# A change to a kernel

A Trainium2 kernel in raw Bass. Each change is traced through the code before it is run; then its result is given, and at the end why.

## The reference

~~~python
import numpy as np
import jax
import jax.numpy as jnp
def _softmax(x, axis=-1):
    return jax.nn.softmax(x, axis=axis)
def _gelu(x):
    return jax.nn.gelu(x, approximate=True)
def _silu(x):
    return jax.nn.silu(x)
def _sigmoid(x):
    return jax.nn.sigmoid(x)
def _layernorm(x, axis=-1, eps=1e-05):
    m = jnp.mean(x, axis=axis, keepdims=True)
    v = jnp.var(x, axis=axis, keepdims=True)
    return (x - m) / jnp.sqrt(v + eps)
def _scatter_add(tgt, idx, src, axis=0):
    return tgt.at[idx].add(src)
def _segment_sum(src, seg, n):
    return jax.ops.segment_sum(src, seg, n)
kernel_name = 'mk_adj_resnorm_d1_adj_r2_bf5a75'
def setup_inputs(seed: int=0):
    np.random.seed(seed)
    _w = jnp.asarray
    def _rec_inputs():
        import jax
        import jax.numpy as jnp
        _gk = jax.random.key(seed)
        x = -0.0002928 + 1 * jax.random.normal(jax.random.fold_in(_gk, 1), (8, 1024, 128), jnp.float32)
        _a = jax.random.bernoulli(jax.random.fold_in(_gk, 2), 0.0078125, (8, 1024, 1024))
        _a = jnp.logical_or(_a, jnp.swapaxes(_a, -1, -2))
        _a = jnp.logical_or(_a, jnp.eye(1024, dtype=bool))
        adj = _a.astype(jnp.int32)
        return (x, adj)
    x, adj = _rec_inputs()
    def _L0_gnn_setup():
        import jax, jax.numpy as jnp
        import numpy as np
        B, N, D_IN, D_OUT, R = (8, 1024, 128, 128, 4)
        key = jax.random.key(seed)
        k1, k2, k3, k4 = jax.random.split(key, 4)
        x = jax.random.normal(k1, (B, N, D_IN), dtype=jnp.float32)
        adj = jnp.zeros((1,), dtype=jnp.float32)
        relation = jax.random.randint(k2, (B, N, N), 0, R + 1, dtype=jnp.int32)
        weight = jax.random.normal(k3, (R, D_IN, D_OUT), dtype=jnp.float32) * 0.05
        bias = jax.random.normal(k4, (D_OUT,), dtype=jnp.float32) * 0.05
        return {'x': x, 'adj': adj, 'relation': relation, 'weight': weight, 'bias': bias}
    _L0_gnn_all = _L0_gnn_setup()
    _L0_gnn_in = {k: v for k, v in _L0_gnn_all.items() if k in ('adj', 'weight', 'bias')}
    del _L0_gnn_all
    return {'x': x, 'adj': adj, 'L0_gnn_adj': _L0_gnn_in['adj'], 'L0_gnn_weight': _L0_gnn_in['weight'], 'L0_gnn_bias': _L0_gnn_in['bias']}
def reference(x, adj, L0_gnn_adj, L0_gnn_weight, L0_gnn_bias):
    import jax
    import jax.numpy as jnp
    def _L0_gnn_ref(x, adj, relation, weight, bias):
        import jax, jax.numpy as jnp
        import numpy as np
        B, N, D_IN, D_OUT, R = (8, 1024, 128, 128, 4)
        rel_ids = jnp.arange(1, weight.shape[0] + 1, dtype=relation.dtype)
        masks = (relation[None] == rel_ids[:, None, None, None]).astype(x.dtype)
        h = jnp.einsum('rbnm,bmd->rbnd', masks, x)
        y = jnp.einsum('rbnd,rdo->bno', h, weight)
        return y + bias
    x = _layernorm(x + _L0_gnn_ref(x, L0_gnn_adj, adj, L0_gnn_weight, L0_gnn_bias), axis=-1)
    return x
_drawn_inputs = setup_inputs
def setup_inputs(seed=0):
    import zlib
    import numpy as np
    out = dict(_drawn_inputs(seed))
    spreads = {}
    factors = {'L0_gnn_bias': 2.706}
    for name, (base, spread) in spreads.items():
        noise = np.random.default_rng([zlib.crc32(name.encode()), seed]).standard_normal(out[name].shape)
        drawn = base * np.exp(spread * noise) if base else spread * noise
        out[name] = jnp.asarray(drawn.astype(out[name].dtype))
    for name, factor in factors.items():
        out[name] = (out[name] * factor).astype(out[name].dtype)
    return out
~~~

## The kernel

This version passes the check below.

~~~python
from contextlib import ExitStack
import concourse.bass as bass
from concourse import mybir
P = 128
FP32 = mybir.dt.float32
BF16 = mybir.dt.bfloat16
FP16 = mybir.dt.float16
INT32 = mybir.dt.int32
UINT16 = mybir.dt.uint16
ALU = mybir.AluOpType
ACT = mybir.ActivationFunctionType
AX = mybir.AxisListType
EPS = 1e-5
LEAST = 2.0 ** -3
MOST = 2.0 ** 15
class Group:
    def __init__(self, b, first, count, index, place):
        self.b, self.first, self.count, self.index, self.place = b, first, count, index, place
        self.bank = index % 2
        self.units = range(first, first + count)
        self.us = slice(first, first + count)
        self.cols = slice(first * P, (first + count) * P)
class Rows:
    def __init__(self, b, first, count, index):
        self.b, self.first, self.count, self.index = b, first, count, index
        self.units = range(first, first + count)
        self.us = slice(first, first + count)
def adj_resnorm_kernel(nc, x, adj, weight, bias, out):
    B, N, D = x.shape
    R = weight.shape[0]
    J = N // P
    EARLY = 2
    HALF = J // 2
    PAIRS = J // 2
    GU = 4
    T_BANKS = 4
    ADJ_SLOTS = 3
    assert J == 8 and R > 1 and B >= 4 and D == P
    def step(b):
        return J if b < EARLY else 2
    def rows_of(tensor, b, first, count):
        S = step(b)
        view = tensor[b].rearrange("(k p s) d -> p k s d", p=P, s=S)
        k, s = divmod(first, S)
        if count >= S:
            return view[:, k:k + count // S, :, :]
        return view[:, k, s:s + count, :]
    def units_of(tile, b, first, count):
        part = tile[:, first:first + count, :]
        return part.rearrange("p (k s) d -> p k s d", s=step(b)) if count >= step(b) else part
    def split(b):
        if b == 0:
            return [(0, 1), (1, 1), (2, 2), (4, 2), (6, 2)]
        if b == 1:
            return [(0, 2), (2, 2), (4, 2), (6, 2)]
        return [(0, 4), (4, 2), (6, 1), (7, 1)] if b == B - 1 else [(0, 4), (4, 4)]
    groups = []
    for b in range(B):
        for place, (first, count) in enumerate(split(b)):
            groups.append(Group(b, first, count, len(groups), place))
    sets = [Rows(b, 0, J, b) for b in range(B - 1)] + [Rows(B - 1, 0, 4, B - 1), Rows(B - 1, 4, 4, B)]
    LAST = len(groups) - 4
    def last_group_of(b):
        return max(g.index for g in groups if g.b == b)
    def group_of(b, u):
        return [g.index for g in groups if g.b == b and u in g.units][0]
    def ends_batch(g):
        return g.index == last_group_of(g.b)
    def coming_after(g):
        return range(GU, J) if g.index == LAST else groups[g.index + 1].units
    def unit_no(b, u):
        return J * b + u
    def pair_no(b, k):
        return PAIRS * b + k
    def alone(b, u):
        return b == 0 or (b == 1 and u < 2)
    def loads_of(b, k):
        return 16 * len([c for c in range(b % ADJ_SLOTS, b + 1, ADJ_SLOTS) if not alone(c, 2 * k)])
    def pairs_checked_by(g):
        first = [1, 2, 2, 3, 4, 5, 6, 7, 8, 11, 13]
        if g.index < len(first):
            return first[g.index]
        return min(PAIRS * (g.b + 1) + (2 if ends_batch(g) else 0), PAIRS * B)
    ctx = ExitStack()
    with ctx:
        def sb(name, shape, dt):
            return ctx.enter_context(nc.sbuf_tensor(name, shape, dt))
        def pb(name, shape, dt):
            return ctx.enter_context(nc.psum_tensor(name, shape, dt))
        def sem(name):
            return ctx.enter_context(nc.semaphore(name))
        ident = sb("ident", [P, P], BF16)
        ones = sb("ones", [P, 1], FP32)
        row_of_ones = sb("row_of_ones", [1, P], FP32)
        bias_row = sb("bias_row", [1, D], FP32)
        minus = sb("minus", [P, 1], FP32)
        eps = sb("eps", [P, 1], FP32)
        bias_sb = sb("bias_sb", [P, D], FP32)
        w_sb = sb("w_sb", [P, R, D], FP32)
        adj_sb = sb("adj_sb", [P, ADJ_SLOTS, J, N], INT32)
        junk = sb("junk", [P, 2, 2, N], BF16)
        mask_t = sb("mask_t", [P, 2, J, N], BF16)
        x_sb = sb("x_sb", [P, B, J, D], FP32)
        x_hi = sb("x_hi", [P, 2, J, D], FP16)
        x_lo = sb("x_lo", [P, 2, J, D], FP16)
        row_max = sb("row_max", [P, B, J], FP32)
        h_all = sb("h_all", [P, R, GU * P], FP32)
        rows = x_sb
        stats = sb("stats", [P, J, 6], FP32)
        moments = sb("moments", [P, B, J, 2], FP32)
        std = sb("std", [P, J], FP32)
        first_guess = sb("first_guess", [P, J], FP32)
        once, twice = (sb(name, [P, J], FP32) for name in ("once", "twice"))
        sixteenth, product, better, minus_mean = (sb(name, [P, J], FP32) for name in
                                                  ("sixteenth", "product", "better", "minus_mean"))
        rstd = sb("rstd", [P, B, J], FP32)
        shift = sb("shift", [P, B, J], FP32)
        squares = sb("squares", [P, B * PAIRS], FP32)
        odd = sb("odd", [P, 3], FP32)
        high = sb("high", [P, 1], FP32)
        worst = sb("worst", [P, 1], FP32)
        found = sb("found", [P, 1], FP32)
        again = sb("again", [1, 1], INT32)
        ids_t = [pb(f"ids_t{n}", [P, J, P], BF16) for n in range(T_BANKS)]
        h_ps = [pb(f"h_ps{n}", [P, GU * P], FP32) for n in range(2)]
        y_ps = pb("y_ps", [P, GU, D], FP32)
        small = pb("small", [P, 4, J], FP32)
        guess, square, whole, inverse = (small[:, n, :] for n in range(4))
        mean, variance = moments[:, :, :, 0], moments[:, :, :, 1]
        def y_of(g):
            if g.index <= LAST:
                return y_ps
            return ids_t[g.index - LAST][:, :, :].bitcast(FP32).rearrange("p j q -> p (j q)").rearrange("p (n d) -> p n d", d=D)
        s_w = sem("weights_loaded")
        s_bias = sem("bias_loaded")
        s_spread = sem("bias_spread")
        s_biased = sem("bias_ready")
        s_unit = [[sem(f"unit_loaded{b}{u}") if alone(b, u) else None for u in range(J)] for b in range(EARLY)]
        s_x = [sem(f"x_loaded{b}") for b in range(B)]
        s_adj = [[sem(f"adj_loaded{slot}{k}") for k in range(PAIRS)] for slot in range(ADJ_SLOTS)]
        s_out = sem("rows_stored")
        s_last = sem("last_rows_stored")
        s_zero = sem("ident_zeroed")
        s_ident = sem("ident_ready")
        s_const = sem("constants_ready")
        s_still = sem("zeros_ready")
        s_tr = sem("units_transposed")
        s_mask = sem("units_masked")
        s_check = sem("pairs_checked")
        s_hi0, s_lo0 = sem("half_of_first_hi_ready"), sem("half_of_first_lo_ready")
        s_hi = sem("hi_ready")
        s_lo = sem("lo_ready")
        s_rm = sem("row_maxima_ready")
        s_xb = sem("xb_ready")
        s_prod = sem("groups_multiplied")
        s_h = sem("h_copied")
        s_y = sem("groups_projected")
        s_sum = sem("groups_summed")
        s_var = sem("variances_ready")
        s_std = sem("std_ready")
        s_guess = sem("guess_ready")
        s_rstd = sem("rstd_ready")
        s_rstd_last = sem("last_rstd_ready")
        s_norm = sem("rows_normalised")
        s_aside = sem("last_rows_normalised_by_act")
        s_done = sem("last_rows_normalised_by_dve")
        s_found = sem("found_ready")
        s_count = sem("count_ready")
        s_again = sem("again_ready")
        s_entered = sem("second_pass_entered")
        g_w = sem("g_weights_loaded")
        g_x = sem("g_x_loaded")
        g_adj = [sem(f"g_adj_loaded{n}") for n in range(PAIRS)]
        g_out, g_batch = sem("g_rows_stored"), sem("g_batches_stored")
        g_hi, g_rest, g_mid, g_lo, g_xb = (sem(f"g_{n}_ready") for n in ("hi", "rest", "mid", "lo", "xb"))
        g_cast, g_tr, g_mask = sem("g_units_cast"), sem("g_units_transposed"), sem("g_units_masked")
        g_prod, g_h, g_y = sem("g_products_done"), sem("g_h_copied"), sem("g_projected")
        g_sum, g_stats, g_var = sem("g_summed"), sem("g_stats"), sem("g_var")
        g_std, g_norm = sem("g_std"), sem("g_normalised")
        g_root = [sem(f"g_root{n}") for n in range(4)]
        NG = 2
        ids = adj_sb[:, 1, 0:4, :].bitcast(BF16).rearrange("p a (c j q) -> p (a c) j q", j=J, q=P)
        xb = adj_sb[:, 2, 0:2, :].bitcast(FP32).rearrange("p t (j d) -> p t j d", d=D)
        parts = [x_hi[:, 0].bitcast(BF16), x_hi[:, 1].bitcast(BF16), x_lo[:, 0].bitcast(BF16)]
        rest = xb[:, 1]
        masks = mask_t[:, 0]
        S = J
        x_v, adj_v, out_v = (t.rearrange("b (p s) d -> b p s d", s=S) for t in (x, adj, out))
        def halves(t, n):
            return t[..., n * GU * P:(n + 1) * GU * P]
        def wait_for_stores(engine):
            engine.wait_ge(s_out, 16 * (B - 1))
            engine.wait_ge(s_last, 16 * len(sets[B - 1:]))
        def wait_for_rstd(engine, r):
            engine.wait_ge(s_rstd_last if r.index == B else s_rstd, 1 if r.index == B else r.index + 1)
        def second_pass(engine, program):
            engine.wait_ge(s_again, 1)
            with engine.If(engine.value_load(again[0:1, 0:1], min_val=0, max_val=P) > 0):
                engine.drain()
                wait_for_stores(engine)
                engine.sem_inc(s_entered, 1)
                engine.wait_ge(s_entered, 5)
                program(engine)
        def second_sp(sp):
            sp.dma_start(w_sb[:, 1:R, :], weight[1:R].rearrange("r d o -> d r o")).then_inc(g_w, 16)
            with sp.Fori(0, B) as b:
                sp.dma_start(x_sb[:, 0], x_v[b]).then_inc(g_x, 16)
                for k in range(PAIRS):
                    sp.dma_start(adj_sb[:, 0, 2 * k:2 * k + 2, :], adj_v[b, :, 2 * k:2 * k + 2, :]).then_inc(g_adj[k], 16)
                for g in range(NG):
                    sp.wait_ge(g_norm, NG * b + g + 1)
                    sp.dma_start(out_v[b, :, g * GU:(g + 1) * GU, :], rows[:, 1, g * GU:(g + 1) * GU, :]).then_inc(g_out, 16)
                sp.wait_ge(g_out, 16 * NG * (b + 1))
                sp.sem_inc(g_batch, 1)
        def second_pool(pool):
            with pool.Fori(0, B) as b:
                pool.wait_ge(g_x, 16 * (b + 1))
                nc.gpsimd.tensor_tensor(xb[:, 0], x_sb[:, 0],
                                        bias_sb[:, :].unsqueeze(1).to_broadcast([P, J, D]),
                                        ALU.add).then_inc(g_xb, 1)
        def second_act(act):
            with act.Fori(0, B) as b:
                for u in range(J):
                    act.wait_ge(g_adj[u // 2], 16 * (b + 1))
                    nc.scalar.activation(ids[:, u].rearrange("p (k s) q -> p k s q", s=S),
                                         adj_sb[:, 0, u, :].rearrange("p (k q s) -> p k s q", q=P, s=S),
                                         ACT.Relu).then_inc(g_cast, 1)
                act.wait_ge(g_x, 16 * (b + 1))
                nc.scalar.activation(parts[0], x_sb[:, 0], ACT.Copy).then_inc(g_hi, 1)
                for g in range(NG):
                    for r in range(R):
                        done = R * (NG * b + g) + r
                        act.wait_ge(g_prod, done + 1)
                        nc.scalar.activation(h_all[:, r, :], h_ps[r % 2][:, :], ACT.Copy).then_inc(g_h, 1)
                    act.wait_ge(g_var, NG * b + g + 1)
                    us = slice(g * GU, (g + 1) * GU)
                    nc.scalar.activation(std[:, us], variance[:, 0, us], ACT.Sqrt, scale=0.25,
                                         bias=eps[:, 0:1]).then_inc(g_std, 1)
        def second_pe(pe):
            pe.wait_ge(g_w, 16)
            with pe.Fori(0, B) as b:
                for g in range(NG):
                    for n in range(GU):
                        pe.wait_ge(g_cast, J * b + GU * g + n + 1)
                        if g:
                            pe.wait_ge(g_mask, R * GU * (NG * b + g))
                        for j in range(J):
                            last = nc.tensor.transpose(ids_t[n][:, j, :], ids[:, g * GU + n, j, :], ident[:, :])
                        last.then_inc(g_tr, 1)
                    pe.wait_ge(g_hi, b + 1)
                    pe.wait_ge(g_lo, b + 1)
                    for r in range(R):
                        done = R * (NG * b + g) + r
                        pe.wait_ge(g_mask, GU * (done + 1))
                        if r >= 2:
                            pe.wait_ge(g_h, done - 1)
                        for j in range(J):
                            for n, part in enumerate(parts):
                                last = nc.tensor.matmul(
                                    h_ps[r % 2][:, :], part[:, j, :], halves(masks[:, j, :], r % 2),
                                    start=(j == 0 and n == 0), stop=(j == J - 1 and n == len(parts) - 1))
                        last.then_inc(g_prod, 1)
                    pe.wait_ge(g_h, R * (NG * b + g + 1))
                    for n in range(GU):
                        for r in range(R):
                            last = nc.tensor.matmul(y_ps[:, n, :], h_all[:, r, n * P:(n + 1) * P],
                                                    w_sb[:, r, :], start=(r == 0), stop=(r == R - 1))
                    last.then_inc(g_y, 1)
        def second_dve(dve):
            with dve.Fori(0, B) as b:
                dve.wait_ge(g_hi, b + 1)
                nc.vector.tensor_tensor(rest, x_sb[:, 0], parts[0], ALU.subtract).then_inc(g_rest, 1)
                dve.wait_ge(g_rest, b + 1)
                nc.vector.tensor_copy(parts[1], rest).then_inc(g_mid, 1)
                dve.wait_ge(g_mid, b + 1)
                nc.vector.tensor_tensor(parts[2], rest, parts[1], ALU.subtract).then_inc(g_lo, 1)
                for g in range(NG):
                    us = slice(g * GU, (g + 1) * GU)
                    for r in range(R):
                        if r >= 2:
                            dve.wait_ge(g_prod, R * (NG * b + g) + r - 1)
                        for n in range(GU):
                            dve.wait_ge(g_tr, J * b + GU * g + n + 1)
                            at = (r % 2 * GU + n) * P
                            nc.vector.tensor_scalar(masks[:, :, at:at + P], ids_t[n][:, :, :], float(r + 1),
                                                    None, ALU.is_equal).then_inc(g_mask, 1)
                    dve.wait_ge(g_xb, b + 1)
                    dve.wait_ge(g_y, NG * b + g + 1)
                    nc.vector.tensor_tensor(rows[:, 1, us, :], y_ps[:, :, :], xb[:, 0, us, :], ALU.add).then_inc(g_sum, 1)
                    dve.wait_ge(g_sum, NG * b + g + 1)
                    for u in range(g * GU, (g + 1) * GU):
                        last = nc.vector.bn_stats(stats[:, u, :], rows[:, 1, u, :])
                    last.then_inc(g_stats, 1)
                    dve.wait_ge(g_stats, NG * b + g + 1)
                    nc.vector.memset(square[:, us], 0.0)
                    for u in range(g * GU, (g + 1) * GU):
                        last = nc.vector.bn_aggr(moments[:, 0, u, :], stats[:, u, :])
                    last.then_inc(g_var, 1)
                    dve.wait_ge(g_std, NG * b + g + 1)
                    nc.vector.reciprocal(guess[:, us], std[:, us]).then_inc(g_root[0], 1)
                    dve.wait_ge(g_root[0], NG * b + g + 1)
                    nc.vector.scalar_tensor_tensor(out=square[:, us], in0=variance[:, 0, us], scalar=EPS,
                                                   in1=guess[:, us], op0=ALU.add, op1=ALU.mult).then_inc(g_root[1], 1)
                    dve.wait_ge(g_root[1], NG * b + g + 1)
                    nc.vector.scalar_tensor_tensor(out=whole[:, us], in0=square[:, us], scalar=0.25,
                                                   in1=std[:, us], op0=ALU.mult, op1=ALU.add).then_inc(g_root[2], 1)
                    dve.wait_ge(g_root[2], NG * b + g + 1)
                    nc.vector.reciprocal(rstd[:, 0, us], whole[:, us]).then_inc(g_root[3], 1)
                    dve.wait_ge(g_root[3], NG * b + g + 1)
                    for u in range(g * GU, (g + 1) * GU):
                        last = nc.vector.tensor_scalar(rows[:, 1, u, :], rows[:, 1, u, :], mean[:, 0, u:u + 1],
                                                       rstd[:, 0, u:u + 1], ALU.subtract, ALU.mult)
                    last.then_inc(g_norm, 1)
        block = ctx.enter_context(nc.Block(no_gpsimd_drain=True))
        @block.sync
        def _(sp):
            def load_x(b):
                sp.dma_start(units_of(x_sb[:, b], b, 0, J), rows_of(x, b, 0, J)).then_inc(s_x[b], 16)
            def load_unit(b, u):
                sp.dma_start(adj_sb[:, b, u:u + 1, :], rows_of(adj, b, u, 1)).then_inc(s_unit[b][u], 16)
            def load_adj(b, k):
                slot = b % ADJ_SLOTS
                if b >= ADJ_SLOTS:
                    sp.wait_ge(s_tr, unit_no(b - ADJ_SLOTS, 2 * k + 1) + 1)
                    sp.wait_ge(s_check, pair_no(b - ADJ_SLOTS, k) + 1)
                sp.dma_start(units_of(adj_sb[:, slot], b, 2 * k, 2), rows_of(adj, b, 2 * k, 2)).then_inc(s_adj[slot][k], 16)
            def store(r, signal):
                sp.dma_start(rows_of(out, r.b, r.first, r.count),
                             units_of(rows[:, r.b], r.b, r.first, r.count)).then_inc(signal, 16)
            load_unit(0, 0)
            load_unit(0, 1)
            sp.dma_start(w_sb[:, 0, :], weight[0]).then_inc(s_w, 16)
            for u in range(2, J):
                load_unit(0, u)
            load_unit(1, 0)
            load_x(1)
            load_unit(1, 1)
            for k in range(1, PAIRS):
                load_adj(1, k)
            load_x(2)
            for b in range(EARLY, B):
                for k in range(PAIRS):
                    load_adj(b, k)
                if b + 1 < B:
                    load_x(b + 1)
            for r in sets:
                sp.wait_ge(s_norm, r.index + 1)
                if r.index >= B - 2:
                    sp.wait_ge(s_aside, r.index - (B - 3))
                if r.index == B:
                    sp.wait_ge(s_done, 1)
                store(r, s_last if r.index > B - 2 else s_out)
            second_pass(sp, second_sp)
            wait_for_stores(sp)
        @block.gpsimd
        def _(pool):
            nc.gpsimd.memset(ident[:, :], 0.0).then_inc(s_zero, 1)
            pool.wait_ge(s_zero, 1)
            nc.gpsimd.affine_select(out=ident[:, :], in_=ident[:, :], compare_op=ALU.not_equal, fill=1.0,
                                    base=0, pattern=[[-1, P]], channel_multiplier=1).then_inc(s_ident, 1)
            def split_lo(b):
                pool.wait_ge(s_hi, b + 1)
                if b >= 2:
                    pool.wait_ge(s_prod, last_group_of(b - 2) + 1)
                nc.gpsimd.tensor_tensor(x_lo[:, b % 2], x_sb[:, b], x_hi[:, b % 2],
                                        ALU.subtract).then_inc(s_lo, 1)
            def add_bias(b):
                pool.wait_ge(s_lo, b + 1)
                nc.gpsimd.tensor_tensor(x_sb[:, b], x_sb[:, b],
                                        bias_sb[:, :].unsqueeze(1).to_broadcast([P, J, D]),
                                        ALU.add).then_inc(s_xb, 1)
            s_six, s_gg, s_vgg, s_better, s_root = (sem(n) for n in ("sixteenth_ready", "first_product", "second_product",
                                                                     "factor_ready", "pool_root_ready"))
            def roots(r):
                slot = r.b
                pool.wait_ge(s_var, r.index + 1)
                nc.gpsimd.tensor_scalar(sixteenth[:, r.us], variance[:, slot, r.us], EPS, -1.0 / 16.0,
                                        ALU.add, ALU.mult)
                nc.gpsimd.tensor_scalar(minus_mean[:, r.us], mean[:, slot, r.us], -1.0, None, ALU.mult).then_inc(s_six, 1)
                pool.wait_ge(s_six, r.index + 1)
                pool.wait_ge(s_guess, r.index + 1)
                nc.gpsimd.tensor_tensor(product[:, r.us], sixteenth[:, r.us], first_guess[:, r.us],
                                        ALU.mult).then_inc(s_gg, 1)
                pool.wait_ge(s_gg, r.index + 1)
                nc.gpsimd.tensor_tensor(better[:, r.us], product[:, r.us], first_guess[:, r.us],
                                        ALU.mult).then_inc(s_vgg, 1)
                pool.wait_ge(s_vgg, r.index + 1)
                nc.gpsimd.tensor_scalar(product[:, r.us], better[:, r.us], 0.75, None, ALU.add).then_inc(s_better, 1)
                pool.wait_ge(s_better, r.index + 1)
                nc.gpsimd.tensor_tensor(rstd[:, slot, r.us], product[:, r.us], first_guess[:, r.us],
                                        ALU.mult).then_inc(s_root, 1)
                pool.wait_ge(s_root, r.index + 1)
                nc.gpsimd.tensor_tensor(shift[:, slot, r.us], minus_mean[:, r.us], rstd[:, slot, r.us],
                                        ALU.mult).then_inc(s_rstd, 1)
            def normalise(r, units):
                wait_for_rstd(pool, r)
                slot = r.b
                for u in units:
                    last = nc.gpsimd.tensor_scalar(rows[:, slot, u, :], rows[:, slot, u, :], rstd[:, slot, u:u + 1],
                                                   shift[:, slot, u:u + 1], ALU.mult, ALU.add)
                last.then_inc(s_norm, 1)
            pool.wait_ge(s_biased, 1)
            add_bias(0)
            for b in range(B - 1):
                split_lo(b + 1)
                if b >= 1:
                    roots(sets[b - 1])
                    normalise(sets[b - 1], sets[b - 1].units)
                add_bias(b + 1)
            full, ra, rb = sets[B - 2:]
            roots(full)
            normalise(full, full.units[:4])
            roots(ra)
            normalise(ra, ra.units[:2])
            normalise(rb, rb.units[:1])
            second_pass(pool, second_pool)
        @block.scalar
        def _(act):
            def check(b, k):
                slot = b % ADJ_SLOTS
                at = pair_no(b, k)
                if alone(b, 2 * k):
                    act.wait_ge(s_unit[b][2 * k], 16)
                    act.wait_ge(s_unit[b][2 * k + 1], 16)
                else:
                    act.wait_ge(s_adj[slot][k], loads_of(b, k))
                if at >= 2:
                    act.wait_ge(s_check, at - 1)
                nc.scalar.activation(junk[:, at % 2], adj_sb[:, slot, 2 * k:2 * k + 2, :], ACT.Square,
                                     scale=2.0, bias=minus[:, 0:1],
                                     accum_out=squares[:, at:at + 1]).then_inc(s_check, 1)
            def split_hi(b, js, signal):
                act.wait_ge(s_x[b], 16)
                if b >= 2:
                    act.wait_ge(s_prod, last_group_of(b - 2) + 1)
                    act.wait_ge(s_rm, b - 1)
                nc.scalar.activation(x_hi[:, b % 2, js], x_sb[:, b, js], ACT.Copy).then_inc(signal, 1)
            def copy_h(g):
                act.wait_ge(s_prod, g.index + 1)
                nc.scalar.activation(h_all[:, g.bank, 0:g.count * P], h_ps[g.bank][:, 0:g.count * P], ACT.Copy).then_inc(s_h, 1)
            def root(r):
                act.wait_ge(s_var, r.index + 1)
                nc.scalar.activation(std[:, r.us], variance[:, r.b, r.us], ACT.Sqrt, scale=0.25,
                                     bias=eps[:, 0:1]).then_inc(s_std, 1)
            def normalise(r, units):
                wait_for_rstd(act, r)
                for u in units:
                    last = nc.scalar.activation(rows[:, r.b, u, :], rows[:, r.b, u, :], ACT.Identity,
                                                bias=shift[:, r.b, u:u + 1], scale=rstd[:, r.b, u:u + 1])
                return last
            act.dma_start(units_of(x_sb[:, 0], 0, 0, J), rows_of(x, 0, 0, J)).then_inc(s_x[0], 16)
            act.dma_start(bias_row[:, :], bias.rearrange("(a d) -> a d", a=1)).then_inc(s_bias, 16)
            act.preload_act_table(ACT.Sqrt)
            split_hi(0, slice(0, HALF), s_hi0)
            split_hi(0, slice(HALF, J), s_hi)
            act.wait_ge(s_spread, 1)
            nc.scalar.activation(bias_sb[:, :], y_ps[:, 0, :], ACT.Copy).then_inc(s_biased, 1)
            act.wait_ge(s_const, 1)
            check(0, 0)
            for g in groups[1:LAST]:
                b = g.b
                copy_h(groups[g.index - 1])
                if ends_batch(g):
                    split_hi(b + 1, slice(0, J), s_hi)
                todo = range(pairs_checked_by(groups[g.index - 1]), pairs_checked_by(g))
                for n, at in enumerate(todo):
                    check(at // PAIRS, at % PAIRS)
                    q = groups[g.index - 2] if g.index >= 2 else None
                    if n == 0 and q and ends_batch(q):
                        root(sets[q.b])
            a, c, e, d = groups[LAST:]
            copy_h(groups[LAST - 1])
            for at in range(pairs_checked_by(groups[LAST - 1]), pairs_checked_by(a)):
                check(a.b, at % PAIRS)
            copy_h(a)
            full, ra, rb = sets[B - 2:]
            root(full)
            copy_h(c)
            normalise(full, full.units[4:5])
            copy_h(e)
            root(ra)
            normalise(full, full.units[5:7])
            copy_h(d)
            normalise(full, full.units[7:]).then_inc(s_aside, 1)
            root(rb)
            normalise(ra, ra.units[2:]).then_inc(s_aside, 1)
            normalise(rb, rb.units[1:2]).then_inc(s_aside, 1)
            second_pass(act, second_act)
        @block.tensor
        def _(pe):
            def transpose_unit(b, u):
                slot = b % ADJ_SLOTS
                if alone(b, u):
                    pe.wait_ge(s_unit[b][u], 16)
                elif u % 2 == 0:
                    pe.wait_ge(s_adj[slot][u // 2], loads_of(b, u // 2))
                bank = ids_t[u % T_BANKS]
                if unit_no(b, u) >= T_BANKS:
                    pe.wait_ge(s_mask, unit_no(b, u) - T_BANKS + 1)
                words = adj_sb[:, slot, u, :].bitcast(BF16).rearrange("p (k q s t) -> p k s t q", q=P, s=step(b), t=2)
                for j in range(J):
                    last = nc.tensor.transpose(bank[:, j, :], words[:, j // step(b), j % step(b), 0, :], ident[:, :])
                last.then_inc(s_tr, 1)
            def products(g, n, of):
                todo = [(j, part) for part in (x_hi, x_lo) for j in range(J)]
                lo, hi = len(todo) * n // of, len(todo) * (n + 1) // of
                if n == 0:
                    pe.wait_ge(s_mask, unit_no(g.b, g.units[-1]) + 1)
                    if g.index:
                        pe.wait_ge(s_hi, g.b + 1)
                    if g.index >= 2:
                        pe.wait_ge(s_h, g.index - 1)
                if lo <= J < hi and g.index:
                    pe.wait_ge(s_lo, g.b + 1)
                for j, part in todo[lo:hi]:
                    if g.index == 0 and j % HALF == 0:
                        pe.wait_ge(((s_hi0, s_hi) if part is x_hi else (s_lo0, s_lo))[j // HALF], 1)
                    last = nc.tensor.matmul(h_ps[g.bank][:, 0:g.count * P], part[:, g.b % 2, j, :],
                                            mask_t[:, g.b % 2, j, g.cols], start=(j == 0 and part is x_hi),
                                            stop=(j == J - 1 and part is x_lo))
                if hi == len(todo):
                    last.then_inc(s_prod, 1)
            def project(g):
                pe.wait_ge(s_h, g.index + 1)
                if g.index == 0:
                    pe.wait_ge(s_w, 16)
                    pe.wait_ge(s_biased, 1)
                elif g.index <= LAST:
                    pe.wait_ge(s_sum, g.index)
                for n in range(g.count):
                    last = nc.tensor.matmul(y_of(g)[:, n, :], h_all[:, g.bank, n * P:(n + 1) * P], w_sb[:, 0, :],
                                            start=True, stop=True)
                last.then_inc(s_y, 1)
            def idle_turns(n):
                for _ in range(n):
                    nc.tensor.matmul(h_ps[1][:, :], mask_t[:, 1, 0, 0:P], mask_t[:, 1, 0, 0:GU * P], start=True, stop=True)
            pe.wait_ge(s_still, 1)
            idle_turns(9)
            pe.wait_ge(s_ident, 1)
            transpose_unit(0, 0)
            pe.wait_ge(s_const, 1)
            pe.wait_ge(s_bias, 16)
            nc.tensor.matmul(y_ps[:, 0, :], row_of_ones[:, :], bias_row[:, :], start=True, stop=True).then_inc(s_spread, 1)
            idle_turns(2)
            g = groups[0]
            products(g, 0, 2)
            transpose_unit(0, 1)
            products(g, 1, 2)
            g = groups[1]
            products(g, 0, 2)
            transpose_unit(0, 2)
            project(groups[0])
            products(g, 1, 2)
            transpose_unit(0, 3)
            for g in groups[2:LAST + 1]:
                coming = coming_after(g)
                for n, u in enumerate(coming):
                    transpose_unit(groups[g.index + 1].b, u)
                    if n == (len(coming) - 1 if g.index < LAST else 1):
                        project(groups[g.index - 1])
                    products(g, n, len(coming))
            a, c, e, d = groups[LAST:]
            products(c, 0, 2)
            project(a)
            products(c, 1, 2)
            products(e, 0, 1)
            project(c)
            products(d, 0, 1)
            project(e)
            pe.wait_ge(s_found, 1)
            nc.tensor.matmul(ids_t[0][0:1, 0, 0:2].bitcast(FP32), found[:, :], ones[:, :],
                             start=True, stop=True).then_inc(s_count, 1)
            project(d)
            second_pass(pe, second_pe)
        @block.vector
        def _(dve):
            s_odd, s_high = (sem(n) for n in ("odd_ready", "high_ready"))
            s_st = sem("stats_ready")
            s_worst = sem("worst_ready")
            s_n = [sem(f"root{n}") for n in range(4)]
            def row_maxima(b):
                dve.wait_ge(s_hi, b + 1)
                nc.vector.tensor_reduce(row_max[:, b, :], x_hi[:, b % 2], AX.X, ALU.max,
                                        apply_absolute_value=True).then_inc(s_rm, 1)
            def mask_unit(b, u):
                dve.wait_ge(s_tr, unit_no(b, u) + 1)
                if b >= 2:
                    dve.wait_ge(s_prod, group_of(b - 2, u) + 1)
                nc.vector.tensor_scalar(mask_t[:, b % 2, :, u * P:(u + 1) * P], ids_t[u % T_BANKS][:, :, :].bitcast(UINT16),
                                        1.0, None, ALU.mult).then_inc(s_mask, 1)
            def sum_rows(g):
                dve.wait_ge(s_y, g.index + 1)
                dve.wait_ge(s_xb, g.b + 1)
                nc.vector.tensor_tensor(rows[:, g.b, g.us, :], y_of(g)[:, 0:g.count, :],
                                        x_sb[:, g.b, g.us, :], ALU.add).then_inc(s_sum, 1)
            def statistics(g):
                dve.wait_ge(s_sum, g.index + 1)
                for u in g.units:
                    last = nc.vector.bn_stats(stats[:, u, :], rows[:, g.b, u, :])
                last.then_inc(s_st, 1)
            def combine(r, g, units):
                dve.wait_ge(s_st, g.index + 1)
                for u in units:
                    last = nc.vector.bn_aggr(moments[:, r.b, u, :], stats[:, u, :])
                if units[-1] == r.units[-1]:
                    last.then_inc(s_var, 1)
            def offer_guess(r):
                dve.wait_ge(s_std, r.index + 1)
                if r.index:
                    dve.wait_ge(s_rstd, r.index)
                nc.vector.reciprocal(first_guess[:, r.us], std[:, r.us]).then_inc(s_guess, 1)
            def invert(r):
                dve.wait_ge(s_std, r.index + 1)
                nc.vector.reciprocal(guess[:, r.us], std[:, r.us]).then_inc(s_n[0], 1)
            def times_guess(r):
                dve.wait_ge(s_n[0], 1)
                nc.vector.scalar_tensor_tensor(out=once[:, r.us], in0=variance[:, r.b, r.us], scalar=EPS,
                                               in1=guess[:, r.us], op0=ALU.add, op1=ALU.mult).then_inc(s_n[1], 1)
            def times_guess_again(r):
                dve.wait_ge(s_n[1], 1)
                nc.vector.scalar_tensor_tensor(out=twice[:, r.us], in0=once[:, r.us], scalar=-1.0 / 16.0,
                                               in1=guess[:, r.us], op0=ALU.mult, op1=ALU.mult).then_inc(s_n[2], 1)
            def better_guess(r):
                dve.wait_ge(s_n[2], 1)
                nc.vector.scalar_tensor_tensor(out=rstd[:, r.b, r.us], in0=twice[:, r.us], scalar=0.75,
                                               in1=guess[:, r.us], op0=ALU.add, op1=ALU.mult).then_inc(s_n[3], 1)
            def shift_rows(r):
                dve.wait_ge(s_n[3], 1)
                nc.vector.scalar_tensor_tensor(out=shift[:, r.b, r.us], in0=mean[:, r.b, r.us], scalar=-1.0,
                                               in1=rstd[:, r.b, r.us], op0=ALU.mult, op1=ALU.mult).then_inc(s_rstd_last, 1)
            def normalise(r, units):
                wait_for_rstd(dve, r)
                slot = r.b
                for u in units:
                    last = nc.vector.tensor_scalar(rows[:, slot, u, :], rows[:, slot, u, :], mean[:, slot, u:u + 1],
                                                   rstd[:, slot, u:u + 1], ALU.subtract, ALU.mult)
                last.then_inc(s_done, 1)
            def split_lo(b, js, hi, lo):
                dve.wait_ge(hi, 1)
                nc.vector.tensor_tensor(x_lo[:, b % 2, js], x_sb[:, b, js], x_hi[:, b % 2, js],
                                        ALU.subtract).then_inc(lo, 1)
            def find_far():
                dve.wait_ge(s_rm, B)
                nc.vector.tensor_reduce(odd[:, 0:1], row_max[:, :, :], AX.XY, ALU.max).then_inc(s_odd, 1)
                nc.vector.tensor_reduce(odd[:, 1:2], row_max[:, :, :], AX.XY, ALU.min).then_inc(s_odd, 1)
                dve.wait_ge(s_odd, 2)
                nc.vector.tensor_scalar(high[:, :], odd[:, 0:1], MOST, None, ALU.is_ge).then_inc(s_high, 1)
                dve.wait_ge(s_high, 1)
                nc.vector.scalar_tensor_tensor(out=worst[:, :], in0=odd[:, 1:2], scalar=LEAST, in1=high[:, :],
                                               op0=ALU.is_lt, op1=ALU.max).then_inc(s_worst, 1)
            def find():
                dve.wait_ge(s_check, B * PAIRS)
                nc.vector.tensor_reduce(odd[:, 2:3], squares[:, :], AX.X, ALU.max).then_inc(s_odd, 1)
                dve.wait_ge(s_odd, 3)
                dve.wait_ge(s_worst, 1)
                nc.vector.scalar_tensor_tensor(out=found[:, :], in0=odd[:, 2:3], scalar=2.0 * N + 4.0, in1=worst[:, :],
                                               op0=ALU.is_gt, op1=ALU.max).then_inc(s_found, 1)
            nc.vector.memset(mask_t[:, 1, 0, 0:GU * P], 0.0).then_inc(s_still, 1)
            nc.vector.memset(eps[:, :], EPS / 4.0)
            nc.vector.memset(ones[:, :], 1.0)
            nc.vector.memset(row_of_ones[:, :], 1.0)
            nc.vector.memset(minus[:, :], -1.0).then_inc(s_const, 1)
            mask_unit(0, 0)
            split_lo(0, slice(0, HALF), s_hi0, s_lo0)
            split_lo(0, slice(HALF, J), s_hi, s_lo)
            for g in groups[:LAST]:
                n = groups[g.index + 1]
                q = groups[g.index - 2] if g.index >= 2 else None
                r = sets[q.b] if q and ends_batch(q) else None
                if q:
                    sum_rows(q)
                mask_unit(n.b, n.units[0])
                if q:
                    statistics(q)
                if g.place == (3 if g.b == 0 else 0):
                    row_maxima(g.b)
                if n.count > 1:
                    mask_unit(n.b, n.units[1])
                if r:
                    combine(r, q, r.units)
                if n.count == GU:
                    mask_unit(n.b, n.units[2])
                if n.count == GU:
                    mask_unit(n.b, n.units[3])
                if r:
                    offer_guess(r)
            last, a, c, e, d = groups[LAST - 1:]
            r, ra, rb = sets[B - 2:]
            q = groups[LAST - 2]
            sum_rows(q)
            mask_unit(a.b, GU)
            statistics(q)
            row_maxima(a.b)
            mask_unit(a.b, GU + 1)
            sum_rows(last)
            statistics(last)
            mask_unit(a.b, GU + 2)
            combine(r, last, r.units)
            mask_unit(a.b, GU + 3)
            find_far()
            find()
            offer_guess(r)
            sum_rows(a)
            statistics(a)
            combine(ra, a, ra.units)
            sum_rows(c)
            offer_guess(ra)
            statistics(c)
            combine(rb, c, c.units)
            for g in (e, d):
                sum_rows(g)
                statistics(g)
            combine(rb, d, range(J - 2, J))
            dve.wait_ge(s_count, 1)
            nc.vector.tensor_copy(again[:, :], ids_t[0][0:1, 0, 0:2].bitcast(FP32)).then_inc(s_again, 1)
            for part in (invert, times_guess, times_guess_again, better_guess, shift_rows):
                part(rb)
            normalise(rb, rb.units[2:])
            second_pass(dve, second_dve)
def kernel(x, adj, L0_gnn_adj, L0_gnn_weight, L0_gnn_bias):
    import numpy as np
    import concourse.bacc as bacc
    from concourse.bass_utils import run_bass_kernel_spmd
    nc = bacc.Bacc("TRN2", target_bir_lowering=False, num_devices=1)
    arrays = {"x": np.ascontiguousarray(x), "adj": np.ascontiguousarray(adj),
              "weight": np.ascontiguousarray(L0_gnn_weight), "bias": np.ascontiguousarray(L0_gnn_bias)}
    args = [nc.dram_tensor(name, a.shape, mybir.dt.from_np(a.dtype), kind="ExternalInput").ap()
            for name, a in arrays.items()]
    out = nc.dram_tensor("out", arrays["x"].shape, FP32, kind="ExternalOutput").ap()
    adj_resnorm_kernel(nc, *args, out)
    return run_bass_kernel_spmd(nc, [arrays], core_ids=[0]).results[0]["out"]
~~~

## The check

Each version is built for the chip and then run in the instruction-level simulator with its race detector on. The run must end, and the outputs must be finite and agree with the reference within bounds. A version can fail by a data race, a semaphore race, a deadlock, NaN or inf, wrong values, a read of memory that it has not written, or a refusal by the build. The simulator fills memory that was never written with NaN and refuses most reads of bytes that still belong to an earlier tile.

## Change 1, to the kernel above

~~~diff
--- before.py
+++ after.py
@@ -37,7 +37,7 @@
     ADJ_SLOTS = 3
     assert J == 8 and R > 1 and B >= 4 and D == P
     def step(b):
-        return J if b < EARLY else 2
+        return (HALF, J)[b] if b < EARLY else 2
     def rows_of(tensor, b, first, count):
         S = step(b)
         view = tensor[b].rearrange("(k p s) d -> p k s d", p=P, s=S)
@@ -136,6 +136,9 @@
         s_spread = sem("bias_spread")
         s_biased = sem("bias_ready")
         s_unit = [[sem(f"unit_loaded{b}{u}") if alone(b, u) else None for u in range(J)] for b in range(EARLY)]
+        s_u0 = [sem(f"half_of_first_unit_loaded{n}") for n in range(2)]
+        s_x0 = [sem(f"half_of_first_x_loaded{n}") for n in range(2)]
+        s_tr0, s_mask0 = sem("half_of_first_unit_transposed"), sem("half_of_first_unit_masked")
         s_x = [sem(f"x_loaded{b}") for b in range(B)]
         s_adj = [[sem(f"adj_loaded{slot}{k}") for k in range(PAIRS)] for slot in range(ADJ_SLOTS)]
         s_out = sem("rows_stored")
@@ -327,7 +330,9 @@
             def store(r, signal):
                 sp.dma_start(rows_of(out, r.b, r.first, r.count),
                              units_of(rows[:, r.b], r.b, r.first, r.count)).then_inc(signal, 16)
-            load_unit(0, 0)
+            for n in range(2):
+                cols = slice(n * N // 2, (n + 1) * N // 2)
+                sp.dma_start(adj_sb[:, 0, 0:1, cols], rows_of(adj, 0, 0, 1)[:, :, cols]).then_inc(s_u0[n], 16)
             load_unit(0, 1)
             sp.dma_start(w_sb[:, 0, :], weight[0]).then_inc(s_w, 16)
             for u in range(2, J):
@@ -419,8 +424,12 @@
             def check(b, k):
                 slot = b % ADJ_SLOTS
                 at = pair_no(b, k)
+                if b == 0 and k == 0:
+                    act.wait_ge(s_u0[0], 16)
+                    act.wait_ge(s_u0[1], 16)
+                elif alone(b, 2 * k):
+                    act.wait_ge(s_unit[b][2 * k], 16)
                 if alone(b, 2 * k):
-                    act.wait_ge(s_unit[b][2 * k], 16)
                     act.wait_ge(s_unit[b][2 * k + 1], 16)
                 else:
                     act.wait_ge(s_adj[slot][k], loads_of(b, k))
@@ -429,8 +438,8 @@
                 nc.scalar.activation(junk[:, at % 2], adj_sb[:, slot, 2 * k:2 * k + 2, :], ACT.Square,
                                      scale=2.0, bias=minus[:, 0:1],
                                      accum_out=squares[:, at:at + 1]).then_inc(s_check, 1)
-            def split_hi(b, js, signal):
-                act.wait_ge(s_x[b], 16)
+            def split_hi(b, js, loaded, signal):
+                act.wait_ge(loaded, 16)
                 if b >= 2:
                     act.wait_ge(s_prod, last_group_of(b - 2) + 1)
                     act.wait_ge(s_rm, b - 1)
@@ -448,11 +457,12 @@
                     last = nc.scalar.activation(rows[:, r.b, u, :], rows[:, r.b, u, :], ACT.Identity,
                                                 bias=shift[:, r.b, u:u + 1], scale=rstd[:, r.b, u:u + 1])
                 return last
-            act.dma_start(units_of(x_sb[:, 0], 0, 0, J), rows_of(x, 0, 0, J)).then_inc(s_x[0], 16)
+            for n in range(2):
+                act.dma_start(units_of(x_sb[:, 0], 0, n * HALF, HALF), rows_of(x, 0, n * HALF, HALF)).then_inc(s_x0[n], 16)
             act.dma_start(bias_row[:, :], bias.rearrange("(a d) -> a d", a=1)).then_inc(s_bias, 16)
             act.preload_act_table(ACT.Sqrt)
-            split_hi(0, slice(0, HALF), s_hi0)
-            split_hi(0, slice(HALF, J), s_hi)
+            split_hi(0, slice(0, HALF), s_x0[0], s_hi0)
+            split_hi(0, slice(HALF, J), s_x0[1], s_hi)
             act.wait_ge(s_spread, 1)
             nc.scalar.activation(bias_sb[:, :], y_ps[:, 0, :], ACT.Copy).then_inc(s_biased, 1)
             act.wait_ge(s_const, 1)
@@ -461,7 +471,7 @@
                 b = g.b
                 copy_h(groups[g.index - 1])
                 if ends_batch(g):
-                    split_hi(b + 1, slice(0, J), s_hi)
+                    split_hi(b + 1, slice(0, J), s_x[b + 1], s_hi)
                 todo = range(pairs_checked_by(groups[g.index - 1]), pairs_checked_by(g))
                 for n, at in enumerate(todo):
                     check(at // PAIRS, at % PAIRS)
@@ -490,7 +500,10 @@
         def _(pe):
             def transpose_unit(b, u):
                 slot = b % ADJ_SLOTS
-                if alone(b, u):
+                first = b == 0 and u == 0
+                if first:
+                    pe.wait_ge(s_u0[0], 16)
+                elif alone(b, u):
                     pe.wait_ge(s_unit[b][u], 16)
                 elif u % 2 == 0:
                     pe.wait_ge(s_adj[slot][u // 2], loads_of(b, u // 2))
@@ -499,20 +512,25 @@
                     pe.wait_ge(s_mask, unit_no(b, u) - T_BANKS + 1)
                 words = adj_sb[:, slot, u, :].bitcast(BF16).rearrange("p (k q s t) -> p k s t q", q=P, s=step(b), t=2)
                 for j in range(J):
+                    if first and j == HALF:
+                        last.then_inc(s_tr0, 1)
+                        pe.wait_ge(s_u0[1], 16)
                     last = nc.tensor.transpose(bank[:, j, :], words[:, j // step(b), j % step(b), 0, :], ident[:, :])
                 last.then_inc(s_tr, 1)
             def products(g, n, of):
                 todo = [(j, part) for part in (x_hi, x_lo) for j in range(J)]
                 lo, hi = len(todo) * n // of, len(todo) * (n + 1) // of
                 if n == 0:
-                    pe.wait_ge(s_mask, unit_no(g.b, g.units[-1]) + 1)
                     if g.index:
+                        pe.wait_ge(s_mask, unit_no(g.b, g.units[-1]) + 1)
                         pe.wait_ge(s_hi, g.b + 1)
                     if g.index >= 2:
                         pe.wait_ge(s_h, g.index - 1)
                 if lo <= J < hi and g.index:
                     pe.wait_ge(s_lo, g.b + 1)
                 for j, part in todo[lo:hi]:
+                    if g.index == 0 and part is x_hi and j % HALF == 0:
+                        pe.wait_ge((s_mask0, s_mask)[j // HALF], 1)
                     if g.index == 0 and j % HALF == 0:
                         pe.wait_ge(((s_hi0, s_hi) if part is x_hi else (s_lo0, s_lo))[j // HALF], 1)
                     last = nc.tensor.matmul(h_ps[g.bank][:, 0:g.count * P], part[:, g.b % 2, j, :],
@@ -535,13 +553,13 @@
                 for _ in range(n):
                     nc.tensor.matmul(h_ps[1][:, :], mask_t[:, 1, 0, 0:P], mask_t[:, 1, 0, 0:GU * P], start=True, stop=True)
             pe.wait_ge(s_still, 1)
-            idle_turns(9)
+            idle_turns(7)
             pe.wait_ge(s_ident, 1)
             transpose_unit(0, 0)
+            idle_turns(1)
             pe.wait_ge(s_const, 1)
             pe.wait_ge(s_bias, 16)
             nc.tensor.matmul(y_ps[:, 0, :], row_of_ones[:, :], bias_row[:, :], start=True, stop=True).then_inc(s_spread, 1)
-            idle_turns(2)
             g = groups[0]
             products(g, 0, 2)
             transpose_unit(0, 1)
@@ -582,6 +600,11 @@
                 dve.wait_ge(s_hi, b + 1)
                 nc.vector.tensor_reduce(row_max[:, b, :], x_hi[:, b % 2], AX.X, ALU.max,
                                         apply_absolute_value=True).then_inc(s_rm, 1)
+            def mask_first_unit():
+                for js, transposed, masked in ((slice(0, HALF), s_tr0, s_mask0), (slice(HALF, J), s_tr, s_mask)):
+                    dve.wait_ge(transposed, 1)
+                    nc.vector.tensor_scalar(mask_t[:, 0, js, 0:P], ids_t[0][:, js, :].bitcast(UINT16),
+                                            1.0, None, ALU.mult).then_inc(masked, 1)
             def mask_unit(b, u):
                 dve.wait_ge(s_tr, unit_no(b, u) + 1)
                 if b >= 2:
@@ -660,7 +683,7 @@
             nc.vector.memset(ones[:, :], 1.0)
             nc.vector.memset(row_of_ones[:, :], 1.0)
             nc.vector.memset(minus[:, :], -1.0).then_inc(s_const, 1)
-            mask_unit(0, 0)
+            mask_first_unit()
             split_lo(0, slice(0, HALF), s_hi0, s_lo0)
             split_lo(0, slice(HALF, J), s_hi, s_lo)
             for g in groups[:LAST]:
~~~

### Trace

1. Hunks in order.
   - `step(b)`: batch 0 gets 4, batch 1 stays 8. Touches `rows_of`, `units_of`, `words`.
   - New semaphores `s_u0[2]`, `s_x0[2]`, `s_tr0`, `s_mask0`.
   - SP: unit (0,0) of `adj_sb` arrives in two column halves.
   - ACT `check`: waits for pair (0,0) change.
   - ACT `split_hi`: takes the semaphore as an argument; x of batch 0 loads in two halves; later calls pass `s_x[b + 1]`.
   - PE `transpose_unit`: first unit is split at j = 4, touching PSUM `ids_t[0]`, `s_tr0`, `s_u0`.
   - PE `products`: group 0 waits on `s_mask0`, then `s_mask`.
   - PE `idle_turns`: 9 and 2 become 7 and 1.
   - DVE: `mask_first_unit` replaces `mask_unit(0, 0)`, reading `ids_t[0]` in halves.

2. Does the new layout of batch 0 remain consistent? `"(k p s) d -> p k s d"` with s = 4, p = 128 gives k = 2. Unit u holds row (u//4)*512 + p*4 + u%4. `rows_of(adj, 0, 5, 1)` gives divmod(5, 4) = (1, 1), hence `view[:, 1, 1:2, :]`. In `words`, 2048 bf16 entries split as k = 2, q = 128, s = 4, t = 2. Then j = 5 selects columns 512 + 4q + 1, the same nodes that `x_sb` unit 5 holds. The store of batch 0 uses `view[:, 0:2, :, :]` against `[P, 2, 4, D]`, so shapes agree. Batch 1 still has step 8 and k = 1. The layout closes.

3. Do the column halves match the transposes they release? `cols` is 0:512 for n = 0 and 512:1024 for n = 1. j = 0..3 has j//4 = 0 and reads int32 columns 4q + j, at most 511; j = 4..7 reads 512..1023. PE waits `s_u0[0]` before j = 0 and `s_u0[1]` before j = 4. Each DMA has its own semaphore and the wait is for the full 16. No unwritten byte is read there.

4. Does any reader still wait on a semaphore nobody raises? `s_unit[0][0]` is no longer incremented. `transpose_unit(0, 0)` takes the `first` branch. `check(0, 0)` waits both `s_u0` entries, then `s_unit[0][1]`; `check(0, 1)` waits `s_unit[0][2]` and `[3]`. `s_x[0]` is also unused now: `split_hi` receives `s_x0[0]`, `s_x0[1]`, and later `s_x[1]` up to `s_x[7]`. No orphan wait remains.

5. x of batch 0. `units_of(x_sb[:, 0], 0, 4, 4)` is `[P, 1, 4, D]`, and `rows_of(x, 0, 4, 4)` is `view[:, 1:2, :, :]`: equal shapes. `split_hi` on units 0..3 waits `s_x0[0]`, on 4..7 `s_x0[1]`. DVE `split_lo` follows `s_hi0` or `s_hi`. Pool `add_bias(0)` waits `s_lo` >= 1, whose producer waited on `s_hi`, raised on ACT after both x waits. Its write of `x_sb` is therefore after both loads.

6. Counts. The j = 7 transpose raises `s_tr` to 1; the j = 3 transpose raises `s_tr0` to 1, attached to the instruction itself. The second mask half raises `s_mask` to 1, so unit 1 still waits `s_tr` >= 2 and `transpose_unit(0, 4)` still waits `s_mask` >= 1. DVE is a strict FIFO by the Trainium skill's TensorE page, so that value covers the first half too. No wait shifted.

7. Could group 0 read an unready mask? `products(g, 0, 2)` has `todo[0:8]`, all x_hi. At j = 0 it waits `s_mask0` and `s_hi0`; at j = 4 it waits `s_mask` and `s_hi`. `todo[8:16]`, x_lo, comes after those and waits `s_lo0`, `s_lo`. Masks at j = 0..3 come from `mask_t[:, 0, 0:4, 0:P]`, raised by `s_mask0`. Closed.

8. Deadlock? The SP and ACT loads go out before any waits on compute. PE j = 4 needs only a DMA; DVE's first half needs j = 3; its second needs j = 7; `split_lo` follows. ACT waits `s_spread`, which PE raises after the transposes, `s_const` and `s_bias`, all already on their way. No cycle. The moved idle turn writes `h_ps[1]` ahead of group 1 on the same queue and reads zeros covered by `s_still`.

9. Is `ids_t[0]` shared by two engines at the same time? Its shape is `[P, J, P]` BF16, so 8 * 128 * 2 = 2048 bytes per partition: one whole PSUM bank. Half j = 0..3 is bytes 0..1023 and half j = 4..7 is bytes 1024..2047, in that same bank and on all 128 partitions.
   - PE: after j = 3, `last.then_inc(s_tr0, 1)`, then `pe.wait_ge(s_u0[1], 16)`, then four transposes writing bytes 1024..2047.
   - DVE: `dve.wait_ge(s_tr0, 1)`, then `tensor_scalar` reading `ids_t[0][:, 0:4, :]`.

10. Does anything order the DVE read against PE j = 4..7? PE waits only for a DMA semaphore there; it waits on `s_mask0` later, in `products`. DVE's first read waits only on `s_tr0`. The second DVE read waits `s_tr`, but that does not hold back the first. If the second column half has landed, PE writes straight on while DVE is reading 512 elements per partition. The byte ranges are disjoint, yet the skill's PSUM page says that a TensorE write and a VectorE access to one bank and quadrant collide even at disjoint columns, and asks for semaphores per bank. The pair is unordered on every schedule; overlap in time depends on the arrival of the second DMA.

11. Does the old code have this exposure? `mask_unit(0, 0)` waited for `s_tr` >= 1, after all eight transposes, and reuse of the bank waits `s_mask`. Likewise `y_ps` is guarded by `s_biased` and `s_sum`, and `h_ps` by `s_h`. Every other PE/DVE or PE/ACT handover in the first pass is by whole bank, so the split first unit is the only new such pair.

12. Weighing: layout, counts, shapes, first writes and liveness close. The one finding is the bank of `ids_t[0]`, written by PE for j = 4..7 while DVE may read j = 0..3, with no semaphore between. It occurs at the very start, before any output. The remaining doubt is whether the detector judges by bank or by bytes; the bytes themselves are disjoint. The forecast is a PSUM bank conflict reported as a data race.

Verdict before the run: it fails with a data race (chance of passing: 22 in 100).

### Result

The version failed with a data race.

~~~text
PsumBankConflict: PSUM bank conflict (core 0): PE WRITE(ids_t0) and the earlier DVE READ(ids_t0) both use PSUM bank 0, partitions 0-31, and nothing orders them: the earlier instruction is DVE instruction #6 and engine PE is only synchronized with DVE instructions through #1.
Prior Instruction I-2407 : DVE TensorScalarPtr wait:S[half_of_first_unit_transposed]>=1 out=[dt.bfloat16@mask_t_set:[[16384, 128], [1024, 4], [1, 128]]] in=[dt.uint16@ids_t0_set:[[1024, 128], [1, 512]], 1] op0=AluOpType.mult reverse0=False op1=AluOpType.bypass reverse1=False apply_transpose=False is_tensor_scalar_addr=False is_scalar_tensor_tensor=False is_tensor_tensor_scan=False negate_second_output=False  update:S[half_of_first_unit_masked]++1
Current Instruction I-810 :  PE Matmult wait:S[half_of_first_unit_loaded1]>=16 out=[dt.bfloat16@ids_t0_set+512:[[1024, 128], [1, 128]]] in=[dt.bfloat16@ident_set:[[128, 128], [1, 128]], dt.bfloat16@adj_sb_set+1024:[[49152, 128], [8, 128]]] start_tensor_calc=True stop_tensor_calc=True is_transpose=True tile_size=(128, 128) tile_position=(0, 0) 
~~~

## Trying a fix

Steps 9 and 10 found this fault: the current instruction is the j = 4 transpose behind `s_u0[1]`, the earlier one the first masking read, DVE #6. PE is synchronized only through DVE #1, the `s_still` memset. PE must wait for `s_mask0` before its second half.

~~~diff
--- before.py
+++ after.py
@@ -516,4 +516,5 @@
                         last.then_inc(s_tr0, 1)
                         pe.wait_ge(s_u0[1], 16)
+                        pe.wait_ge(s_mask0, 1)
                     last = nc.tensor.transpose(bank[:, j, :], words[:, j // step(b), j % step(b), 0, :], ident[:, :])
                 last.then_inc(s_tr, 1)
~~~

`s_mask0` is raised by the DVE read of the first half, so the j = 4 to 7 writes to bank 0 follow it, and the second read already follows `s_tr`. No cycle arises: that DVE instruction needs only `s_tr0`, which the j = 3 transpose raises earlier. No count moves. The remaining risk is a fault that the early stop hid, for example in the new batch 0 layout, whose shapes and row order close. Chance of passing: 93 in 100.

The patched version passed the check.

The pass confirms the cause and shows that no second fault was hidden behind it in this check; the patched version was not run on a chip. The added `pe.wait_ge(s_mask0, 1)` cures the fault with just the missing order. It gives up the overlap of the j = 4 to 7 transposes with the first masking read; a separate bank for one half would be another place to mend. The split loads and the two-part masking stay.

## Why change 1 failed

The deciding rule is on the Trainium skill's PSUM page: PSUM is guarded by bank and quadrant, and disjoint columns do not help. Before the change, `mask_unit(0, 0)` read only after `s_tr`, once all eight transposes were done.

A chip would be harmed when the accesses overlap: the page gives `PSUM_COLLISION`, status 1004, and mostly wrong data for colliding reads. That overlap depends on when the second DMA half lands (not run).

The trace in hindsight. Steps 9 and 10 decided it, and they hold. Step 8's "The SP and ACT loads go out before any waits on compute" is too broad: from batch 3 on, `load_adj` waits on `s_tr` and `s_check`. It does hold for the loads that this change touches.

Recounted: 4 × 128 = 512 elements read, column 4 × 127 + 3 = 511, and unit 4's wait of 4 − 4 + 1 = 1; all agree with the code.

Step 12's doubt, whether the detector judges "by bank or by bytes", is settled: by bank. The pass of the patched version bears out the layout, counts and liveness that steps 2 to 8 closed. With its new wait, the wait on `s_mask0` in `products` is already met when PE reaches it.

To carry over. When a handover from TensorE to VectorE is split into halves of one PSUM tile, check whether both halves lie in one 2 KiB bank and share a 32-partition quadrant; if so, the later write needs a wait on the earlier read, or its own bank.
